# A change to a kernel

A Trainium2 kernel in raw Bass. Each change is traced through the code before it is run; then its result is given, and at the end why.

## The inputs

From the reference program:

~~~python
kernel_name = 'mk_gnn_resnorm_d2_gnn_r8_50bbb3'
~~~

The reference program's inputs, by name, type and shape:

~~~text
x: float32 [1250, 512]
src: int32 [20000]
dst: int32 [20000]
edge_attr_512: float32 [20000, 512]
L0_gnn_gate_W: float32 [512, 4]
L0_gnn_gate_b: float32 [4]
L0_gnn_Wl: float32 [4, 2, 512, 512]
L0_gnn_bl: float32 [4, 2, 512]
L0_gnn_Wr: float32 [4, 2, 512, 512]
L1_gnn_path_coeffs: float32 [64]
L1_gnn_path_indices: int32 [64, 3]
~~~

## The kernel

This version passes the check below. Parts that the changes do not touch are left out, as marked.

~~~python
import concourse.bass as bass
from concourse import mybir
from contextlib import ExitStack
from itertools import count
F32 = mybir.dt.float32
F32R = mybir.dt.float32r
BF16 = mybir.dt.bfloat16
FP16 = mybir.dt.float16
I32 = mybir.dt.int32
ALU = mybir.AluOpType
ACT = mybir.ActivationFunctionType
AX = mybir.AxisListType
P = 128
N = 1250
NT = (N + P - 1) // P
NP = NT * P
LAST = N - (NT - 1) * P
D = 512
KT = D // P
NE = 4
E = 20000
EP = 125
ET = E // EP
EXT, PATHS = 32, 64
BLK = 4
NB = (ET + BLK - 1) // BLK
TAIL = BLK
G = 8
NG = ET // G
PC = 16
NC = PATHS // PC
CW = PC * EXT
SPANS = [(0, 4), (4, 4), (8, 2)]
EPS = 1e-5
RANKS = 2
TR = (NP + 3 * (P - 1)) // P
SLOTS = RANKS * TR
RING = NT // 2
EXACT = 2048.0
ZV = 6
class Chain:
    def __init__(self, eng, sem):
        self.eng, self.sem, self.n = eng, sem, 0
    def __call__(self, ins, running=0):
        self.n += 1
        ins.then_inc(self.sem, 1)
        if self.n > running:
            self.eng.wait_ge(self.sem, self.n - running)
def experts_stage(nc, ctx, dram, keep):
    def sb(name, shape, dt=F32):
        return ctx.enter_context(nc.sbuf_tensor(name, shape, dt))
    def sem(name):
        return ctx.enter_context(nc.semaphore(name))
    with ExitStack() as first:
        XT = first.enter_context(nc.sbuf_tensor("XT", [P, KT, NP], F32))
    RH, RL = sb("RH", [P, RING, D], F32R), sb("RL", [P, RING, D], F32R)
    ring = nc.sbuf_base - 2 * RING * D * 4
    AGX = keep["shared"][:, :].rearrange("p (k n) -> p k n", k=KT)
    with ExitStack() as first:
        def sb1(name, shape, dt=F32):
            return first.enter_context(nc.sbuf_tensor(name, shape, dt))
        X = sb1("X", [P, NT, D])
        HH = sb1("HH", [P, NT, D], F32R)
        HL = sb1("HL", [P, NT, D], F32R)
        AT = sb1("AT", [P, NT, NP])
    ATR = AT[:, :, :].bitcast(F32R)
    H1 = sb("H1", [P, NE, NT, D])
    hidden_rows = nc.sbuf_base - NE * NT * D * 4
    W = sb("W", [P, NE, 2, KT, D])
# ... lines 70 to 73 left out
    with ExitStack() as first:
        INV = first.enter_context(nc.sbuf_tensor("INV", [P, NP], F32))
        AG1 = first.enter_context(nc.sbuf_tensor("AG1", [P, NP], F32))
    INVB = INV[:, :].bitcast(BF16)
    GLT = INV[0:NE, :]
    AROW = sb("AROW", [P, NP], F32R)
    ATS = sb("ATS", [P, NT, P], F32R)
    BB = sb("BB", [P, 2, D])
    BIASED1 = AG1[:, 0:2 * D].rearrange("p (a d) -> p a d", a=2)
    small = keep["shared"][:, :].rearrange("p (n d) -> p n d", d=D)
    AGN, AGT, OWT, BIASED = small[:, 0, :], small[:, 1, :].rearrange("p (k n) -> p k n", k=KT), small[:, 2, :].rearrange("p (k n) -> p k n", k=KT), small[:, 3, :]
    OWN, BASE = small[:, 4:6, :], small[:, 6:8, :]
    GW = sb("GW", [P, KT, NE])
    GB = sb("GB", [P, NE])
    GL = sb("GL", [P, NT, NE])
    RANK = sb("RANK", [P, NT, NE])
    GM = sb("GM", [P, NT])
    GX = sb("GX", [P, NT])
    STATS = sb("STATS", [P, 6])
    MV = sb("MV", [P, 2])
    RSTD = sb("RSTD", [P, 1])
# ... lines 95 to 114 left out
    ROWS = X[:, 0:5, :].rearrange("p t d -> p (t d)").rearrange("p (a n) -> p a n", a=2)
    blocks = sb("blocks", [1, 2, NT], I32)
    CH = sb("CH", [P, RANKS, NE, NT])
    CH16 = sb("CH16", [P, RANKS, NE, NT], BF16)
    SPREAD, PACKED = INVB[:, 0:NT * ET], INV[0:1, NT * ET // 2:]
    spare = AG1[:, 2 * D:]
    PLACE, TOTAL = (spare[:, i * RANKS * NE * NT:(i + 1) * RANKS * NE * NT].rearrange("p (r e t) -> p r e t", r=RANKS, e=NE) for i in range(2))
    RUN = spare[:, 2 * RANKS * NE * NT:2 * RANKS * NE * NT + RANKS * NE * (NT + 1)].rearrange("p (r e t) -> p r e t", r=RANKS, e=NE)
# ... lines 123 to 125 left out
    OFF = sb("OFF", [P, RANKS, NE])
    STEPS = sb("STEPS", [P, TR])
    HROW = sb("HROW", [P, NE])
    PICK = sb("PICK", [P, RANKS, NT, NE])
    WHERE = sb("WHERE", [P, RANKS, NT])
    WHEREI = sb("WHEREI", [P, RANKS, NT], I32)
    NODE = sb("NODE", [P, NT], I32)
    NODEF = sb("NODEF", [P, NT])
    LIST = sb("LIST", [P, SLOTS, 8], I32)
    ENTRY = sb("ENTRY", [P, RANKS, NT, 8], I32)
    SLOT = sb("SLOT", [1, RANKS, TR, NE])
    EXPERT = sb("EXPERT", [1, 2, SLOTS + 1], I32)
# ... lines 138 to 152 left out
    agg_ps, agg_read = sem("agg_ps"), sem("agg_read")
    rows_ps, rows_ready, rows_stored = sem("rows_ps"), sem("rows_ready"), [sem(f"rows_stored{i}") for i in range(2)]
    chosen_ready, places_ps, entries_ready = sem("chosen_ready"), sem("places_ps"), sem("entries_ready")
    list_made, list_cleared, listed, list_loaded = sem("list_made"), sem("list_cleared"), sem("listed"), sem("list_loaded")
    dense_ps, dense_read, h1_ready, h1_stored = sem("dense_ps"), sem("dense_read"), sem("h1_ready"), sem("h1_stored")
    arow_loaded, turned_ps, turned = sem("arow_loaded"), sem("turned_ps"), sem("turned")
    own_loaded, own_ps, own_read, base_loaded = [sem(f"own_loaded{i}") for i in range(2)], sem("own_ps"), sem("own_read"), sem("base_loaded")
    part_high, part_low, part_used = sem("part_high"), sem("part_low"), sem("part_used")
    near_read, nearT_ps, nearT_read = sem("near_read"), sem("nearT_ps"), sem("nearT_read")
    slot_ps, slot_read, row_ready, row_stored = sem("slot_ps"), keep["slot_read"], sem("row_ready"), [sem(f"row_stored{i}") for i in range(2)]
    slot_bias = [sem(f"slot_bias{i}") for i in range(2)]
    var_ready, std_ready, made = sem("var_ready"), sem("std_ready"), sem("made")
    waited_a, waited_v, waited_t = sem("waited_a1"), sem("waited_v1"), sem("waited_t1")
    chain_v, chain_p = sem("chain_v"), sem("chain_p")
    def hidden(e, s):
        return H1[:, bass.ds(e, 1), s, :].rearrange("p a d -> p (a d)")
    def experts_of(eng, regs, j, row=0):
        eng.load(regs, EXPERT[0:1, row, bass.ds(j, len(regs))])
        return [eng.snap(r, min_val=0, max_val=NE - 1) for r in regs]
    def slots(eng, body):
        for rank in range(RANKS):
            body(rank * TR, 0, rank - 1 if rank else None)
            body(rank * TR + 1, 1, rank)
            with eng.Fori(1, TR // 2 - rank) as turn:
                body(rank * TR + turn * 2, 0, rank)
                body(rank * TR + turn * 2 + 1, 1, rank)
        body(SLOTS - 2, 0, RANKS - 1)
        body(SLOTS - 1, 1, RANKS - 1, True)
    def sync_program(sp):
        def weights(e, l):
            for side, name in enumerate(("Wl", "Wr")):
                sp.dma_start(W[:, NE - 1 - e, side, :, :], dram[name][e, l, :, :].rearrange("(k p) o -> p k o", p=P)).then_inc(w_loaded[e], 16)
        def bias(slot, e, l):
            sp.dma_start(BB[:, slot, :], dram["bl"][e, l, :].partition_broadcast(P)).then_inc(bias_loaded[slot], 16)
        sp.dma_start(keep["src"][:, :], dram["srcT"]).then_inc(idx_loaded, 16)
        sp.dma_start(dst, dram["dstT"]).then_inc(idx_loaded, 16)
        sp.dma_start(keep["path"][:, :], dram["paths"].rearrange("(a n) -> a n", a=1)).then_inc(idx_loaded, 16)
        for (t0, nt), loaded in zip(SPANS, x_loaded):
            whole = min(nt, NT - 1 - t0)
# ... lines 192 to 220 left out
        for j in range(SLOTS):
# ... lines 222 to 224 left out
            if j >= TR + 2 and j < TR + 2 + G:
                t = j - TR - 2
                sp.dma_start(keep["x2"][0:EP, t, :], dram["edge_attr"][t * EP:(t + 1) * EP, :]).then_inc(keep["x2_loaded"], 16)
            sp.dma_start(BB[:, j % 2, :], dram["bl"][bass.ds(e, 1), 1, :].rearrange("e d -> (e d)").partition_broadcast(P)).then_inc(slot_bias[j % 2], 16)
        for loaded in slot_bias:
            sp.wait_ge(loaded, 16 * TR)
    def gpsimd_program(pool):
        step = Chain(pool, chain_p)
        nc.gpsimd.memset(X[:, NT - 1, :], 0.0).then_inc(x_zeroed, 1)
        nc.gpsimd.iota(iota32, [[1, NP]], base=0, channel_multiplier=0).then_inc(iota_i, 1)
        nc.gpsimd.memset(ones16[:, :], 1.0)
        nc.gpsimd.memset(zero16[:, :], 0.0)
        nc.gpsimd.memset(before16[:, :], 1.0)
        step(nc.gpsimd.memset(ident[:, :], 0.0))
        nc.gpsimd.affine_select(out=ident[:, :], in_=ident[:, :], compare_op=ALU.not_equal, fill=1.0,
                                base=0, pattern=[[-1, P]], channel_multiplier=1).then_inc(consts, 1)
        nc.gpsimd.affine_select(out=before16[:, :], in_=before16[:, :], compare_op=ALU.is_gt, fill=0.0,
                                base=0, pattern=[[1, P]], channel_multiplier=-1)
        nc.gpsimd.iota(NODE[:, :], [[P, NT]], base=0, channel_multiplier=1)
        step(nc.gpsimd.memset(LIST[:, :, :], 0))
        nc.gpsimd.memset(LIST[:, :, 2:3], NP).then_inc(list_made, 1)
        pool.wait_ge(list_cleared, 16)
        pool.wait_ge(entries_ready, 1)
        for r in range(RANKS):
            for t in range(NT):
                nc.gpsimd.indirect_dma_start(out=dram["list"], out_offset=bass.IndirectOffsetOnAxis(ap=WHEREI[:, r, t:t + 1], axis=0),
                                             in_=ENTRY[:, r, t, :], in_offset=None).then_inc(listed, 16)
        def fetch(out, rows, j, column, loaded):
            nc.gpsimd.indirect_dma_start(out=out, out_offset=None, in_=rows,
                                         in_offset=bass.IndirectOffsetOnAxis(ap=LIST[:, j, column:column + 1], axis=0)).then_inc(loaded, 16)
        def write(j):
            pool.wait_ge(row_ready, j + 1)
            nc.gpsimd.indirect_dma_start(out=dram["once"] if j < TR else dram["x_mid"], out_offset=bass.IndirectOffsetOnAxis(ap=LIST[:, j, 2:3], axis=0),
                                         in_=BASE[:, j % 2, :], in_offset=None).then_inc(row_stored[j % 2], 16)
        def base(j):
            if j > 1:
                pool.wait_ge(row_stored[j % 2], 16 * (j // 2))
            if j == TR:
                pool.wait_ge(row_stored[1], 16 * (TR // 2))
            fetch(BASE[:, j % 2, :], dram["x"] if j < TR else dram["once"], j, 0, base_loaded)
        pool.wait_ge(list_loaded, 16)
        for stored in rows_stored:
            pool.wait_ge(stored, 16 * (NT // 2))
        fetch(AROW[:, :], dram["counts"].bitcast(F32R), 0, 0, arow_loaded)
        pool.wait_ge(h1_stored, 16 * NE * NT)
        for j in range(2):
            fetch(OWN[:, j, :], dram["hidden"], j, 1, own_loaded[j])
        base(0)
        for j in range(SLOTS):
            if j + 1 < SLOTS:
                pool.wait_ge(turned_ps, j + 1)
                fetch(AROW[:, :], dram["counts"].bitcast(F32R), j + 1, 0, arow_loaded)
            if 0 < j < SLOTS - 1:
                pool.wait_ge(own_ps, j)
                fetch(OWN[:, (j + 1) % 2, :], dram["hidden"], j + 1, 1, own_loaded[(j + 1) % 2])
            if j > 0:
                write(j - 1)
                base(j)
            if j == 1:
                nc.gpsimd.memset(keep["zrow16"][:, :], 0.0).then_inc(keep["zeroed"], 1)
            if 1 < j < NT + 2:
                w = j - 2
                step(nc.gpsimd.iota(keep["numbers"][:, :], [[1, P]], base=w * P, channel_multiplier=0))
                step(nc.gpsimd.tensor_copy(keep["iota_w"][:, w * P:(w + 1) * P], keep["numbers"][:, :]))
        pool.sem_inc(keep["iota_ready"], 1)
        write(SLOTS - 1)
        for stored in row_stored:
            pool.wait_ge(stored, 16 * TR)
    def scalar_program(act):
        n = 0
        for t0, nt in SPANS:
            for k in range(KT):
# ... lines 297 to 308 left out
        with act.Fori(0, NT // 2) as turn:
            for half in range(2):
                w = turn * 2 + half
                act.wait_ge(window_ps, w + 1)
                nc.scalar.copy(degf[:, bass.ds(w * P, P)], ps[:, half * 4 + 2, 2 * P:3 * P]).then_inc(degrees_read, 1)
                for b, (t0, nt) in enumerate(SPANS):
                    last = nc.scalar.copy(AT[:, t0:t0 + nt, bass.ds(w * P, P)], ps[:, half * 4 + b, 0:nt * P].rearrange("p (t n) -> p t n", n=P))
                last.then_inc(window_read, 1)
        def counts_rows(w):
            act.wait_ge(rows_ps, w + 1)
            if w > 1:
                act.wait_ge(rows_stored[w % 2], 16 * (w // 2))
            for b, (t0, nt) in enumerate(SPANS):
                last = nc.scalar.copy(ROWS[:, w % 2, t0 * P:(t0 + nt) * P], ps[:, b, 0:nt * P])
            last.then_inc(rows_ready, 1)
# ... lines 324 to 335 left out
        regs = [act.alloc_register(f"expert_a{i}") for i in range(2)]
        def high(j, e, s):
            if s >= RING:
                act.wait_ge(part_used, j * NT + s - RING + 1)
            act.sem_inc(waited_a, 1)
            nc.scalar.copy(RH[:, s % RING, :], hidden(e, s)).then_inc(part_high, 1)
        def high_of_next(j, e, s):
            act.wait_ge(part_used, j * NT + RING + s + 1)
            act.sem_inc(waited_a, 1)
            nc.scalar.copy(RH[:, s, :], hidden(e, s)).then_inc(part_high, 1)
        def turned_rows(j):
            act.wait_ge(turned_ps, j + 1)
            act.sem_inc(waited_a, 1)
            for b, (t0, nt) in enumerate(SPANS):
                last = nc.scalar.copy(ATS[:, t0:t0 + nt, :], ps[:, 5 + b, 0:nt * P].rearrange("p (t n) -> p t n", n=P))
            last.then_inc(turned, 1)
        def own_rows(j):
            act.wait_ge(own_ps, j + 1)
            act.sem_inc(waited_a, 1)
            nc.scalar.copy(OWT, ps[:, 4, :].rearrange("p (k n) -> p k n", n=P)).then_inc(own_read, 1)
        act.wait_ge(entries_ready, 1)
        act.sem_inc(waited_a, 1)
# ... lines 358 to 363 left out
        def slot(j, half, before, last=False):
# ... lines 365 to 382 left out
        def root(j):
            act.wait_ge(var_ready, j - TR + 1)
            act.sem_inc(waited_a, 1)
            nc.scalar.activation(RSTD[:, :], RSTD[:, :], ACT.Sqrt).then_inc(std_ready, 1)
        slots(act, slot)
        root(SLOTS - 1)
    def vector_program(dve):
        step = Chain(dve, chain_v)
        dve.wait_ge(idx_loaded, 48)
        nc.vector.tensor_copy(srcF[:, 0:ET], keep["src"][:, :])
        nc.vector.memset(srcF[:, ET:], 0.0)
        nc.vector.memset(keep["dstF"][:, ET:], -1.0)
        nc.vector.tensor_scalar(keep["path"][:, :], keep["path"][:, :], EXT, None, ALU.mult)
# ... lines 396 to 436 left out
        def groups_windows():
            row = INV[0:1, :]
            gp3 = row[:, 0:NT * NG].rearrange("p (w g) -> p w g", w=NT)
            step(nc.vector.tensor_reduce(gp3, keep["present"][:, :, :].rearrange("p w (g k) -> p w g k", k=G), AX.X, ALU.max))
            step(nc.vector.tensor_scalar(row[:, 500:500 + NT], STEPS[0:1, 0:NT], 1.0 / P, None, ALU.mult))
            first_and_end(gp3.rearrange("p w g -> p g w"), NT, NG, keep["windows"][:, :, 0], keep["windows"][:, :, 1], row[:, 500:500 + NT], row[:, 520:520 + NT], row[:, 540:540 + NG], row[:, 560:560 + NG], row[:, 600:600 + NT * NG])
        for i in range(len(SPANS)):
            dve.wait_ge(x_loaded[i], 32 if i == len(SPANS) - 1 else 16)
        dve.wait_ge(high_ready, 1)
        def logits():
            dve.wait_ge(gate_loaded, 48)
            dve.wait_ge(gate_ps, 1)
            step(nc.vector.tensor_tensor(GL[:, :, :], ps[:, 7, 0:NT * NE].rearrange("p (t e) -> p t e", e=NE), GB[:, :].unsqueeze(1).broadcast_to([P, NT, NE]), ALU.add))
            dve.sem_inc(logits_read, 1)
# ... lines 451 to 521 left out
        def flags():
            for j in range(G):
                last = nc.vector.memset(weight[:, j:j + 1], float(2 ** j))
            step(last)
            step(nc.vector.tensor_tensor(spread, keep["present"][:, :, :].rearrange("p w (g k) -> p w g k", k=G), weight.unsqueeze(1).unsqueeze(1).broadcast_to([1, NT, NG, G]), ALU.mult))
            step(nc.vector.tensor_reduce(packed, spread, AX.X, ALU.add))
            step(nc.vector.memset(keep["bits"], 0))
            step(nc.vector.tensor_copy(keep["bits"][:, :, 0:NT].rearrange("p g w -> p w g"), packed))
            dve.sem_inc(keep["bits_ready"], 1)
            step(nc.vector.tensor_scalar(keep["dstF"][:, :], keep["dstF"][:, :], -1.0, None, ALU.mult))
            dve.sem_inc(keep["negated"], 1)
# ... lines 533 to 535 left out
        with dve.Fori(0, NT) as w:
            lo = dve.value_load(blocks[0:1, 0, bass.ds(w, 1)], min_val=0, max_val=ET - 1)
            steps = dve.value_load(blocks[0:1, 1, bass.ds(w, 1)], min_val=1, max_val=NB)
            with dve.Fori(0, steps) as b:
# ... lines 540 to 543 left out
                for j in range(BLK):
                    dve.wait_ge(oh_free, at * BLK + j + 1)
                    nc.vector.tensor_scalar(ohs[0:EP, j, :], iota16[0:EP, :], srcF[:, bass.ds(first + j, 1)], None, ALU.is_equal)
                    nc.vector.tensor_scalar(ohd[0:EP, j, :], iota16[0:EP, bass.ds(w * P, P)], keep["dstF"][:, bass.ds(first + j, 1)], None, ALU.is_equal).then_inc(oh_ready, 1)
                dve.reg_add(done, done, 1)
            nc.vector.tensor_tensor(HL[:, bass.ds(w, 1), :], X[:, bass.ds(w, 1), :], HH[:, bass.ds(w, 1), :].bitcast(F32), ALU.subtract).then_inc(low_ready, 1)
        step(nc.vector.tensor_copy(keep["present"][:, :, :], cnt))
        dve.wait_ge(degrees_read, NT - 1)
# ... lines 552 to 582 left out
        regs = [dve.alloc_register(f"expert_v{i}") for i in range(2)]
        def low(j, e, s):
            dve.wait_ge(part_high, j * NT + s + 1)
            dve.sem_inc(waited_v, 1)
            nc.vector.tensor_tensor(RL[:, s % RING, :], hidden(e, s), RH[:, s % RING, :].bitcast(F32), ALU.subtract).then_inc(part_low, 1)
        def finish(rank, j, half):
# ... lines 589 to 591 left out
            def made_by(n):
                dve.wait_ge(made, at + n)
                dve.sem_inc(waited_v, 1)
            def biased():
                dve.wait_ge(slot_ps, j + 1)
                dve.sem_inc(waited_v, 1)
                dve.wait_ge(slot_bias[half], 8 * (j - half) + 16)
                dve.sem_inc(waited_v, 1)
                nc.vector.tensor_tensor(BIASED, ps[:, half, :], BB[:, half, :], ALU.add).then_inc(made, 1)
            def above():
                made_by(1)
                dve.sem_inc(slot_read, 1)
                nc.vector.tensor_scalar(BIASED, BIASED, 0.0, None, ALU.max).then_inc(made, 1)
            def added():
                made_by(2)
                dve.wait_ge(base_loaded, 16 * (j + 1))
                dve.sem_inc(waited_v, 1)
                nc.vector.scalar_tensor_tensor(row, BIASED, mine[:, 3:4].bitcast(F32), row, ALU.mult, ALU.add).then_inc(row_ready if rank == 0 else made, 1)
            def spread():
                made_by(3)
                nc.vector.bn_stats(STATS[:, :], row).then_inc(made, 1)
            def mean():
                made_by(4)
                nc.vector.bn_aggr(MV[:, :], STATS[:, :]).then_inc(made, 1)
            def variance():
                made_by(5)
                nc.vector.tensor_scalar(RSTD[:, :], MV[:, 1:2], EPS, None, ALU.add).then_inc(var_ready, 1)
            def inverse():
                dve.wait_ge(std_ready, j - TR + 1)
                dve.sem_inc(waited_v, 1)
                nc.vector.reciprocal(RSTD[:, :], RSTD[:, :]).then_inc(made, 1)
            def normalized():
                made_by(6)
                nc.vector.tensor_scalar(row, row, MV[:, 0:1], RSTD[:, 0:1], ALU.subtract, ALU.mult).then_inc(row_ready, 1)
# ... lines 626 to 629 left out
        def slot(j, half, before, last=False):
# ... lines 631 to 640 left out
            if before is not None:
                dve.wait_ge(nearT_ps, j)
                dve.sem_inc(waited_v, 1)
            nc.vector.tensor_scalar(AGN, ps[:, 2, :], LIST[:, bass.ds(j, 1), :].rearrange("p a c -> p (a c)")[:, 4:5].bitcast(F32), None, ALU.mult).then_inc(near_read, 1)
            for s in range(RING):
                if norms:
# ... lines 647 to 653 left out
    def tensor_program(pe):
# ... lines 655 to 660 left out
        for i, (t0, nt) in enumerate(SPANS):
            pe.wait_ge(x_loaded[i], 32 if i == len(SPANS) - 1 else 16)
            for k in range(KT):
                if n >= 2:
# ... lines 665 to 679 left out
        def window(w, half):
# ... lines 681 to 684 left out
            with pe.Fori(0, steps) as blk:
                at = pe.snap(done, min_val=0, max_val=NT * NB)
                for j in range(BLK):
                    pe.wait_ge(oh_ready, at * BLK + j + 1)
                    for s in range(NT):
                        nc.tensor.matmul(ps[:, half * 4 + s // 4, (s % 4) * P:(s % 4 + 1) * P], ohs[0:EP, j, s * P:(s + 1) * P], ohd[0:EP, j, :], start=False, stop=False, skip_group_check=True)
                    nc.tensor.matmul(ps[:, half * 4 + 2, 2 * P:3 * P], ones16[0:EP, :], ohd[0:EP, j, :], start=False, stop=False, skip_group_check=True).then_inc(oh_free, 1)
                pe.reg_add(done, done, 1)
            for b, width in enumerate((4 * P, 4 * P, 3 * P)):
# ... lines 694 to 706 left out
        def sum_rows(k, bank, t0, nt, counts, dt):
            for s in range(NT):
                for part in (HH, HL):
                    mm = nc.tensor.matmul(ps[:, bank, 0:nt * P], part[:, s, k * P:(k + 1) * P].bitcast(dt), counts[:, s, t0 * P:(t0 + nt) * P], start=(s == 0 and part is HH), stop=(s == NT - 1 and part is HL))
            mm.then_inc(agg_ps, 1)
        def aggregate(t0, nt, n, k):
            if n >= 4:
                pe.wait_ge(agg_read, n - 3)
            elif n == 3:
                pe.wait_ge(logits_read, 1)
            with pe.If(beyond < 1):
                sum_rows(k, 4 + n % 4, t0, nt, ATR, F32R)
            with pe.If(beyond > 0):
                sum_rows(k, 4 + n % 4, t0, nt, AT, F32)
        def turn_counts(w):
            def blocks_of(counts, one):
                for s in range(NT):
                    mm = nc.tensor.matmul(ps[:, s // 4, s % 4 * P:(s % 4 + 1) * P], counts[:, s, w * P:(w + 1) * P], one, start=True, stop=True)
                mm.then_inc(rows_ps, 1)
            if w > 0:
                pe.wait_ge(rows_ready, w)
            with pe.If(beyond < 1):
                blocks_of(ATR, identr[:, :])
            with pe.If(beyond > 0):
                blocks_of(AT, ident[:, :])
# ... lines 732 to 761 left out
        regs = [pe.alloc_register(f"expert_t{i}") for i in range(1)]
        def turn_row(j):
            def blocks_of(counts, one):
                for s in range(NT):
                    mm = nc.tensor.matmul(ps[:, 5 + s // 4, s % 4 * P:(s % 4 + 1) * P], counts[:, s * P:(s + 1) * P], one, start=True, stop=True)
                mm.then_inc(turned_ps, 1)
            pe.wait_ge(arow_loaded, 16 * (j + 1))
            pe.sem_inc(waited_t, 1)
            with pe.If(beyond < 1):
                blocks_of(AROW, identr[:, :])
            with pe.If(beyond > 0):
                blocks_of(AROW[:, :].bitcast(F32), ident[:, :])
        def turn_own(j, half):
            pe.wait_ge(own_loaded[half], 8 * (j - half) + 16)
            pe.sem_inc(waited_t, 1)
            for k in range(KT):
                mm = nc.tensor.transpose(ps[:, 4, k * P:(k + 1) * P], OWN[:, half, k * P:(k + 1) * P], ident[:, :])
            mm.then_inc(own_ps, 1)
        def near(j, tiles):
            def rows_of(dt):
                for s in tiles:
                    pe.wait_ge(part_low, j * NT + s + 1)
                    pe.sem_inc(waited_t, 1)
                    for part in (RH, RL):
                        mm = nc.tensor.matmul(ps[:, 2, :], ATS[:, s, :].bitcast(dt), part[:, s % RING, :].bitcast(dt), start=(s == 0 and part is RH), stop=(s == NT - 1 and part is RL))
                    mm.then_inc(part_used, 1)
            with pe.If(beyond < 1):
                rows_of(F32R)
            with pe.If(beyond > 0):
                rows_of(F32)
        def slot(j, half, before, last=False):
            e, = experts_of(pe, regs, j, 1)
            bank = ps[:, half, :]
            def product(side, k):
                own = (AGT, OWT)[side]
                weights = W[:, bass.ds(e, 1), side, k, :].rearrange("p a d -> p (a d)")
                return nc.tensor.matmul(bank, own[:, k, :], weights, start=(side == 1 and k == 0), stop=(side == 0 and k == KT - 1))
            def first_half():
                if isinstance(j, int) and j == TR:
                    pe.wait_ge(w_loaded[NE - 1], 64)
                pe.wait_ge(own_read, j + 1)
                pe.sem_inc(waited_t, 1)
                if not isinstance(j, int) or j > 1:
                    pe.wait_ge(slot_read, j - 1)
                    pe.sem_inc(waited_t, 1)
                for k in range(KT // 2):
                    product(1, k)
# ... lines 809 to 840 left out
def messages_stage(nc, ctx, dram, keep):
    def sem(name):
        return ctx.enter_context(nc.semaphore(name))
    def at(name, shape, dt, offset):
        return nc.alloc_sbuf_tensor_at(name, shape, dt, offset=offset)
    ring, hidden, weights, behind = keep["places"]
    KB16 = G * D * 4
    S = at("S", [P, 2, 2, G, P], F32, ring)
    SQ = at("SQ", [P, G // 2, P], BF16, ring + KB16)
    IDX = at("IDX", [P, 2, G], I32, ring + KB16 + G // 2 * P * 2)
    SUM = at("SUM", [P, NT, PATHS * EXT], F32, hidden)
    PR = [at("PR0", [P, G, CW], F32, weights), at("PR1", [P, G, CW], F32, behind)]
    X1 = [at("X10", [P, G, D], F32, weights + 2 * KB16), at("X11", [P, G, D], F32, weights + KB16)]
    X2 = [keep["x2"], keep["shared"][:, 0:G * D].rearrange("p (g d) -> p g d", d=D)]
    ROW = at("ROW", [P, NT, D], F32, weights + 2 * KB16)
# ... lines 856 to 859 left out
    STATS = sq.bitcast(F32)[:, 0:6 * NT].rearrange("p (t s) -> p t s", s=6)
    MV = sq.bitcast(F32)[:, 6 * NT:8 * NT].rearrange("p (t s) -> p t s", s=2)
    RSTD, SHIFT = (sq.bitcast(F32)[:, i * NT:(i + 1) * NT] for i in (8, 9))
    HALVES = (range(0, NT // 2), range(NT // 2, NT))
    LATE = NT - 2
    def out_tiles(t0, n):
        return PR[t0 // G][:, t0 % G:t0 % G + n, :]
    ps = keep["ps"]
    x2_loaded = [keep["x2_loaded"], sem("x2_loaded1")]
    x1_loaded = [sem(f"x1_loaded{i}") for i in range(2)]
    idx_ready, waited_p, waited_v, waited_a, waited_t = (sem(name) for name in ("idx_ready", "waited_p", "waited_v", "waited_a", "waited_t"))
    zeroed, first_zeroed, sum_zeroed = keep["zeroed"], sem("first_zeroed"), sem("sum_zeroed")
    iota_ready, negated, bits_ready = keep["iota_ready"], keep["negated"], keep["bits_ready"]
    products_ready = sem("products_ready")
    head_loaded, head_ready = sem("head_loaded"), sem("head_ready")
    seeded, chunk_done, stored, cleared = sem("seeded"), sem("chunk_done"), sem("stored"), sem("cleared")
    squares, squares_read, first_ready = sem("squares"), sem("squares_read"), sem("first_ready")
    extra_ready, extra_ps, extra_stored = sem("extra_ready"), sem("extra_ps"), sem("extra_stored")
    res_loaded, out_stored = sem("res_loaded"), sem("out_stored")
    scaled = sem("scaled")
    summed, spread_done, means_done = ([sem(f"{name}{i}") for i in range(2)] for name in ("summed", "spread_done", "means_done"))
    var_ready, std_ready, rstd_done, scales_ready = (sem(name) for name in ("var_readyb", "std_readyb", "rstd_done", "scales_ready"))
    out_first, out_middle, out_late = sem("out_first"), sem("out_middle"), sem("out_late")
    PAIRS = NT * NG * NC
    first_bank, other_bank = ps[:, 0:NC, :], ps[:, NC:2 * NC, :]
    def windows_of(eng, regs, g):
        eng.load(regs, keep["windows"][0:1, bass.ds(g, 1), :].rearrange("p a k -> p (a k)"))
    def bounds(eng, regs):
        return eng.snap(regs[0], min_val=0, max_val=NT - 1), eng.snap(regs[1], min_val=1, max_val=NT)
    def groups(eng, body):
        with eng.Fori(0, NG // 2) as turn:
            for half in range(2):
                body(turn * 2 + half, half, turn)
    def sync_program(sp):
        def load(g, half):
            sp.wait_ge(products_ready, (g + 1) * NC)
            sp.dma_start(X2[half][0:EP, :, :], dram["edge_attr"][bass.ds(g * (G * EP), G * EP), :].rearrange("(g p) d -> p g d", p=EP)).then_inc(x2_loaded[half], 16)
        sp.wait_ge(x1_loaded[0], 16 * (G // 2))
        load(1, 1)
        with sp.Fori(1, NG // 2) as turn:
            for half in range(2):
                load(turn * 2 + half, half)
        sp.wait_ge(products_ready, (NG + 1) * NC)
        sp.dma_start(ROW[:, :, :], dram["x_mid"][0:NP, :].rearrange("(t p) d -> p t d", p=P)).then_inc(res_loaded, 16)
        def store(t0, nt, ready, n):
            sp.wait_ge(ready, n)
            sp.dma_start(dram["out"][t0 * P:(t0 + nt) * P, :].rearrange("(t p) d -> p t d", p=P), out_tiles(t0, nt)).then_inc(out_stored, 16)
# ... lines 907 to 910 left out
    def gpsimd_program(pool):
        def gather(g, half):
            pool.wait_ge(products_ready, (g + 1) * NC)
            nc.gpsimd.tensor_copy(IDX[0:EP, half, :], keep["src"][:, bass.ds(g * G, G)]).then_inc(idx_ready, 1)
            pool.wait_ge(idx_ready, g)
            pool.sem_inc(waited_p, 1)
            for j in range(G):
                nc.gpsimd.indirect_dma_start(out=X1[half][0:EP, j, :], out_offset=None, in_=dram["x_mid"],
                                             in_offset=bass.IndirectOffsetOnAxis(ap=IDX[0:EP, half, j:j + 1], axis=0)).then_inc(x1_loaded[half], 16)
        for j in [*range(G // 2, G), *range(G // 2)]:
            nc.gpsimd.indirect_dma_start(out=X1[0][0:EP, j, :], out_offset=None, in_=dram["x_mid"],
                                         in_offset=bass.IndirectOffsetOnAxis(ap=keep["src"][0:EP, j:j + 1], axis=0)).then_inc(head_loaded if j >= G // 2 else x1_loaded[0], 16)
        gather(1, 1)
        with pool.Fori(1, NG // 2) as turn:
            for half in range(2):
                gather(turn * 2 + half, half)
    def vector_program(dve):
        dve.sem_inc(chunk_done, 2)
# ... lines 929 to 932 left out
        def load_paths(c):
            regs = [dve.alloc_register(f"path_off{next(made)}") for _ in range(2 * PC)]
            dve.load(regs, keep["path"][0:1, c * 2 * PC:(c + 1) * 2 * PC])
            return [dve.snap(r, True, min_val=0, max_val=D - EXT) for r in regs]
        paths, made = [None], count()
        def multiply(c, half, off, tiles, between=None):
            for j in range(PC):
                ins = nc.vector.tensor_tensor(PR[c % 2][0:EP, tiles, j * EXT:(j + 1) * EXT], X1[half][0:EP, tiles, bass.ds(off[j], EXT)], X2[half][0:EP, tiles, bass.ds(off[PC + j], EXT)], ALU.mult)
                if between:
                    ins.then_inc(products_ready, 1) if j == PC - 1 else None
                    between(j)
            return ins
        off = load_paths(0)
        dve.wait_ge(head_loaded, 16 * (G // 2))
        dve.wait_ge(x2_loaded[0], 16 * G)
        multiply(0, 0, off, slice(G // 2, G)).then_inc(head_ready, 1)
        dve.wait_ge(x1_loaded[0], 16 * (G // 2))
        multiply(0, 0, off, slice(0, G // 2)).then_inc(products_ready, 1)
        def products(g, half, turn, between=None):
            for c in range(NC):
                off = paths[0]
                def chunk():
                    if between and c == NC - 1:
                        between(-1)
                    dve.wait_ge(chunk_done, g * NC + c + 1)
                    dve.sem_inc(waited_v, 1)
                    if c == 0:
                        dve.wait_ge(x1_loaded[half], turn * (16 * G) + 16 * (G if half else G // 2))
                        dve.wait_ge(x2_loaded[half], turn * 16 + (16 if half else 16 * G))
                    if between and c == NC - 1:
                        multiply(c, half, off, slice(0, G), between)
                    else:
                        multiply(c, half, off, slice(0, G)).then_inc(products_ready, 1)
                if (half, c) == (0, 0) and not isinstance(turn, int):
                    with dve.If(turn > 0):
                        off = load_paths(0)
                        chunk()
                        dve.sem_inc(waited_v, 1)
                elif (half, c) == (0, 0):
                    off = load_paths(0)
                    chunk()
                else:
                    chunk()
                if (half, c) != (1, NC - 1):
                    paths[0] = load_paths((c + 1) % NC)
        with dve.Fori(0, NG // 2 - 1) as turn:
            for half in range(2):
# ... lines 980 to 982 left out
        LEAD = EARLY + PC // 2
        def load_segs(n):
            regs = [dve.alloc_register(f"seg_off{n + i}") for i in range(4)]
            dve.load(regs, keep["path"][0:1, 2 * PATHS + n:2 * PATHS + n + 4])
            segs[n:n + 4] = [dve.snap(r, True, min_val=0, max_val=D - EXT) for r in regs]
        def add(i, n):
            rows = slice(HALVES[i].start, HALVES[i].stop)
            if n > 0:
                dve.wait_ge(summed[i], n)
            dve.wait_ge(scaled, n + 1)
            seg = ROW[:, rows, bass.ds(segs[n], EXT)]
            nc.vector.tensor_tensor(seg, SUM[:, rows, n * EXT:(n + 1) * EXT], seg, ALU.add).then_inc(summed[i], 1)
        def first_rows(j):
            if j < 0:
                dve.wait_ge(res_loaded, 16)
                for n in range(EARLY):
                    add(0, n)
                load_segs(8)
            elif j % 2:
                add(0, EARLY + j // 2)
            if j == PC - 4:
                load_segs(12)
# ... lines 1005 to 1013 left out
        def spread(i, t):
            if t == HALVES[i].start:
                dve.wait_ge(summed[i], PATHS)
            nc.vector.bn_stats(STATS[:, t, :], ROW[:, t, :]).then_inc(spread_done[i], 1)
        def mean(i, t):
            dve.wait_ge(spread_done[i], t - HALVES[i].start + 1)
            nc.vector.bn_aggr(MV[:, t, :], STATS[:, t, :]).then_inc(means_done[i], 1)
        def variance(i, here):
            dve.wait_ge(means_done[i], NT // 2)
            nc.vector.tensor_scalar(RSTD[:, here], MV[:, here, 1], EPS, None, ALU.add).then_inc(var_ready, 1)
        def inverse(i, here):
            dve.wait_ge(std_ready, i + 1)
            nc.vector.reciprocal(RSTD[:, here], RSTD[:, here]).then_inc(rstd_done, 1)
        def shift(i, here):
            dve.wait_ge(rstd_done, i + 1)
            nc.vector.scalar_tensor_tensor(SHIFT[:, here], MV[:, here, 0], -1.0, RSTD[:, here], ALU.mult, ALU.mult).then_inc(scales_ready, 1)
        def normalize(i):
            tiles = HALVES[i]
            here = slice(tiles.start, tiles.stop)
            for t in tiles:
                yield spread(i, t)
            for t in tiles:
                yield mean(i, t)
            yield variance(i, here)
            yield inverse(i, here)
            yield shift(i, here)
# ... lines 1040 to 1044 left out
        for _ in normalize(1):
# ... lines 1046 to 1048 left out
    def scalar_program(act):
        made, extras, ahead_g, other = (act.alloc_register(name) for name in ("made_a", "extras_a", "ahead_g", "other_a"))
# ... lines 1051 to 1054 left out
        def second_of(span):
            act.reg_add(other, span[0], 1)
            return act.snap(other, min_val=1, max_val=NT - 1)
# ... lines 1058 to 1071 left out
        def group_onehots(g, slot):
            lo, hi = bounds(act, span[slot])
            with act.If(hi - lo > 1):
                with act.If(hi - lo < 3):
                    onehot(g, second_of(span[slot]), slot, 1)
                act.reg_add(made, made, 0)
            onehot(g, lo, slot, 0)
            act.sem_inc(first_ready, 1)
# ... lines 1080 to 1089 left out
        def columns(w, c):
            return SUM[:, bass.ds(w, 1), c * CW:(c + 1) * CW].rearrange("p a n -> p (a n)")
        def store(k, c, slot):
            lo, hi = bounds(act, span[slot])
            act.wait_ge(chunk_done, k + 3)
            act.sem_inc(waited_a, 1)
            with act.If(hi - lo > 1):
                with act.If(hi - lo < 3):
                    nc.scalar.copy(columns(second_of(span[slot]), c), other_bank[:, c, :])
                act.reg_add(made, made, 0)
            nc.scalar.copy(columns(lo, c), first_bank[:, c, :]).then_inc(stored, 1)
            act.wait_ge(stored, k + 1)
            act.sem_inc(waited_a, 1)
        def seed(c, slot):
            lo, hi = bounds(act, span[slot])
            with act.If(hi - lo > 1):
                with act.If(hi - lo < 3):
                    nc.scalar.copy(other_bank[:, c, :], columns(second_of(span[slot]), c))
                act.reg_add(made, made, 0)
            nc.scalar.copy(first_bank[:, c, :], columns(lo, c)).then_inc(seeded, 1)
# ... lines 1110 to 1123 left out
        def factors(c):
            for n in range(c * PC, (c + 1) * PC):
                columns_of = SUM[:, :, n * EXT:(n + 1) * EXT]
                nc.scalar.activation(columns_of, columns_of, ACT.Identity, scale=keep["coef"][:, n:n + 1]).then_inc(scaled, 1)
# ... lines 1128 to 1166 left out
        for half in range(2):
# ... lines 1168 to 1170 left out
        for i, tiles in enumerate((HALVES[0], range(LATE, NT))):
# ... lines 1172 to 1175 left out
            for t in tiles:
                nc.scalar.activation(out_tiles(t, 1)[:, 0, :], ROW[:, t, :], ACT.Identity, bias=SHIFT[:, t:t + 1], scale=RSTD[:, t:t + 1]).then_inc(out_late if i else out_first, 1)
        act.wait_ge(out_late, 2)
        nc.scalar.dma_start(dram["out"][(NT - 1) * P:N, :], out_tiles(NT - 1, 1)[0:LAST, 0, :]).then_inc(out_stored, 16)
    def tensor_program(pe):
# ... lines 1181 to 1187 left out
        def flags_of(g, half):
            lo, hi = bounds(pe, span[half])
            pe.load(flags[half], bits[0:1, bass.ds(g, 1), bass.ds(lo, 2)].rearrange("p a k -> p (a k)"))
        def window(g, c, bank, half, which, flags):
            late = half == 0 and c == 0
            here = pe.snap(flags, min_val=0, max_val=2 ** G - 1)
            for tiles in (range(G // 2, G), range(G // 2 - 1, -1, -1)):
                if late and 0 in tiles:
                    pe.wait_ge(products_ready, (g + 2) * NC + c + 1)
                    pe.sem_inc(waited_t, 1)
                with pe.If(here % 2 ** (G // 2) > 0 if 0 in tiles else here >= 2 ** (G // 2)):
# ... lines 1199 to 1203 left out
        def sums(g, half, turn):
            lo, hi = bounds(pe, span[half])
            for c in range(NC):
                pe.wait_ge(first_ready, g + 1)
                pe.wait_ge(seeded, g * NC + c + 1)
                if half == 0 and c == 0:
                    pe.wait_ge(head_ready, 1)
                    with pe.If(turn > 0):
                        pe.wait_ge(products_ready, (g + 2) * NC + c + 1)
                        pe.sem_inc(waited_t, 1)
                else:
                    pe.wait_ge(products_ready, (g + 2) * NC + c + 1)
                    pe.sem_inc(waited_t, 1)
                with pe.If(hi - lo > 1):
                    with pe.If(hi - lo < 3):
                        window(g, c, other_bank[:, c, :], half, 1, flags[half][1])
                    with pe.If(hi - lo > 2):
                        with pe.Fori(lo + 1, hi) as w:
                            pe.load([other], bits[0:1, bass.ds(g, 1), bass.ds(w, 1)].rearrange("p a k -> p (a k)"))
                            pe.wait_ge(extra_ready, pe.snap(extras, min_val=0, max_val=PAIRS) + 1)
                            pe.sem_inc(waited_t, 1)
                            window(g, c, other_bank[:, c, :], half, 1, other).then_inc(extra_ps, 1)
# ... lines 1226 to 1250 left out
def gnn_kernel(nc, x, srcT, dstT, edge_attr, gate_W, gate_b, Wl, bl, Wr, coeffs, paths, out):
    ctx = ExitStack()
    with ctx:
        x_mid = nc.dram_tensor("x_mid", (NP + 1, D), F32, kind="Internal").ap()
        once = nc.dram_tensor("once", (NP + 1, D), F32, kind="Internal").ap()
        counts = nc.dram_tensor("counts", (NP, NP), F32, kind="Internal").ap()
        hidden = nc.dram_tensor("hidden", (NE * NP, D), F32, kind="Internal").ap()
        lists = nc.dram_tensor("lists", (SLOTS * P, 8), I32, kind="Internal").ap()
        dram = dict(x=x, srcT=srcT, dstT=dstT, edge_attr=edge_attr, gate_W=gate_W, gate_b=gate_b,
                    Wl=Wl, bl=bl, Wr=Wr, coeffs=coeffs, paths=paths, out=out, x_mid=x_mid,
                    once=once, counts=counts, hidden=hidden, list=lists)
        keep = {}
        for name, shape, dt in (("src", [EP, ET], I32),
# ... lines 1264 to 1266 left out
            keep[name] = ctx.enter_context(nc.sbuf_tensor(name + "_kept", shape, dt))
        keep["shared"] = ctx.enter_context(nc.sbuf_tensor("shared_kept", [P, KT * NP], F32))
# ... lines 1269 to 1273 left out
        keep["ps"] = ctx.enter_context(nc.psum_tensor("ps", [P, 8, D], F32))
        for name in ("x2_loaded", "zeroed", "iota_ready", "negated", "bits_ready", "slot_read"):
            keep[name] = ctx.enter_context(nc.semaphore(name + "_kept"))
# ... lines 1277 to 1280 left out
        def _(sp):
            first[0](sp)
            second[0](sp)
        @block.gpsimd
        def _(pool):
            first[1](pool)
            second[1](pool)
        @block.scalar
        def _(act):
            first[2](act)
            second[2](act)
        @block.vector
        def _(dve):
            first[3](dve)
            second[3](dve)
        @block.tensor
        def _(pe):
            first[4](pe)
            second[4](pe)
def kernel(x, src, dst, edge_attr_512, L0_gnn_gate_W, L0_gnn_gate_b, L0_gnn_Wl, L0_gnn_bl, L0_gnn_Wr,
# ... lines 1301 to 1305 left out
    paths = np.asarray(L1_gnn_path_indices)
# ... lines 1307 to 1317 left out
    args = [nc.dram_tensor(f"in_{k}", a.shape, mybir.dt.from_np(a.dtype), kind="ExternalInput").ap() for k, a in arrays.items()]
    out = nc.dram_tensor("out_dram", (N, D), F32, kind="ExternalOutput").ap()
# ... lines 1320 to 1323 left out
~~~

## The check

Each version is built for the chip and then run in the instruction-level simulator with its race detector on. The run must end, and the outputs must be finite and agree with the reference within bounds. A version can fail by a data race, a semaphore race, a deadlock, NaN or inf, wrong values, a read of memory that it has not written, or a refusal by the build. The simulator fills memory that was never written with NaN and refuses most reads of bytes that still belong to an earlier tile.

## Change 1, to the kernel above

~~~diff
--- before.py
+++ after.py
@@ -277,9 +277,12 @@
             if 0 < j < SLOTS - 1:
                 pool.wait_ge(own_ps, j)
                 fetch(OWN[:, (j + 1) % 2, :], dram["hidden"], j + 1, 1, own_loaded[(j + 1) % 2])
-            if j > 0:
+            if j == TR:
                 write(j - 1)
                 base(j)
+            elif j > 0:
+                base(j)
+                write(j - 1)
             if j == 1:
                 nc.gpsimd.memset(keep["zrow16"][:, :], 0.0).then_inc(keep["zeroed"], 1)
             if 1 < j < NT + 2:
@@ -871,7 +874,7 @@
     zeroed, first_zeroed, sum_zeroed = keep["zeroed"], sem("first_zeroed"), sem("sum_zeroed")
     iota_ready, negated, bits_ready = keep["iota_ready"], keep["negated"], keep["bits_ready"]
     products_ready = sem("products_ready")
-    head_loaded, head_ready = sem("head_loaded"), sem("head_ready")
+    head_loaded, middle_loaded, head_ready = sem("head_loaded"), sem("middle_loaded"), sem("head_ready")
     seeded, chunk_done, stored, cleared = sem("seeded"), sem("chunk_done"), sem("stored"), sem("cleared")
     squares, squares_read, first_ready = sem("squares"), sem("squares_read"), sem("first_ready")
     extra_ready, extra_ps, extra_stored = sem("extra_ready"), sem("extra_ps"), sem("extra_stored")
@@ -894,7 +897,7 @@
         def load(g, half):
             sp.wait_ge(products_ready, (g + 1) * NC)
             sp.dma_start(X2[half][0:EP, :, :], dram["edge_attr"][bass.ds(g * (G * EP), G * EP), :].rearrange("(g p) d -> p g d", p=EP)).then_inc(x2_loaded[half], 16)
-        sp.wait_ge(x1_loaded[0], 16 * (G // 2))
+        sp.wait_ge(x1_loaded[0], 16 * (G // 4))
         load(1, 1)
         with sp.Fori(1, NG // 2) as turn:
             for half in range(2):
@@ -917,9 +920,9 @@
             for j in range(G):
                 nc.gpsimd.indirect_dma_start(out=X1[half][0:EP, j, :], out_offset=None, in_=dram["x_mid"],
                                              in_offset=bass.IndirectOffsetOnAxis(ap=IDX[0:EP, half, j:j + 1], axis=0)).then_inc(x1_loaded[half], 16)
-        for j in [*range(G // 2, G), *range(G // 2)]:
+        for j in [*range(G // 2, G), *range(G // 4, G // 2), *range(G // 4)]:
             nc.gpsimd.indirect_dma_start(out=X1[0][0:EP, j, :], out_offset=None, in_=dram["x_mid"],
-                                         in_offset=bass.IndirectOffsetOnAxis(ap=keep["src"][0:EP, j:j + 1], axis=0)).then_inc(head_loaded if j >= G // 2 else x1_loaded[0], 16)
+                                         in_offset=bass.IndirectOffsetOnAxis(ap=keep["src"][0:EP, j:j + 1], axis=0)).then_inc(head_loaded if j >= G // 2 else middle_loaded if j >= G // 4 else x1_loaded[0], 16)
         gather(1, 1)
         with pool.Fori(1, NG // 2) as turn:
             for half in range(2):
@@ -946,8 +949,18 @@
         dve.wait_ge(head_loaded, 16 * (G // 2))
         dve.wait_ge(x2_loaded[0], 16 * G)
         multiply(0, 0, off, slice(G // 2, G)).then_inc(head_ready, 1)
-        dve.wait_ge(x1_loaded[0], 16 * (G // 2))
-        multiply(0, 0, off, slice(0, G // 2)).then_inc(products_ready, 1)
+        next_rows = [dve.alloc_register(f"next_off{j}") for j in range(PC)]
+        def load_next_rows():
+            dve.load(next_rows, keep["path"][0:1, 2 * PC:3 * PC])
+        def load_next_paths():
+            regs = [dve.alloc_register(f"path_off{next(made)}") for _ in range(PC)]
+            dve.load(regs, keep["path"][0:1, 3 * PC:4 * PC])
+            return [dve.snap(r, True, min_val=0, max_val=D - EXT) for r in next_rows + regs]
+        load_next_rows()
+        dve.wait_ge(middle_loaded, 16 * (G // 4))
+        multiply(0, 0, off, slice(G // 4, G // 2))
+        dve.wait_ge(x1_loaded[0], 16 * (G // 4))
+        multiply(0, 0, off, slice(0, G // 4)).then_inc(products_ready, 1)
         def products(g, half, turn, between=None):
             for c in range(NC):
                 off = paths[0]
@@ -957,7 +970,7 @@
                     dve.wait_ge(chunk_done, g * NC + c + 1)
                     dve.sem_inc(waited_v, 1)
                     if c == 0:
-                        dve.wait_ge(x1_loaded[half], turn * (16 * G) + 16 * (G if half else G // 2))
+                        dve.wait_ge(x1_loaded[half], turn * (16 * G) + 16 * (G if half else G // 4))
                         dve.wait_ge(x2_loaded[half], turn * 16 + (16 if half else 16 * G))
                     if between and c == NC - 1:
                         multiply(c, half, off, slice(0, G), between)
@@ -967,7 +980,10 @@
                     with dve.If(turn > 0):
                         off = load_paths(0)
                         chunk()
+                        load_next_rows()
                         dve.sem_inc(waited_v, 1)
+                    paths[0] = load_next_paths()
+                    continue
                 elif (half, c) == (0, 0):
                     off = load_paths(0)
                     chunk()
~~~

### Trace

1. The diff in order.
 - Pool slot loop: for `j > 0` except `j == TR`, `base(j)` moves ahead of `write(j - 1)`. This touches `BASE`, `base_loaded`, `row_stored`, `row_ready`, DRAM `x`, `once` and `x_mid`.
 - A new semaphore `middle_loaded`.
 - The sync `load(1, 1)` gate falls from `16 * (G // 2)` = 64 to `16 * (G // 4)` = 32 on `x1_loaded[0]`.
 - The first eight gathers split 4, 2, 2 over `head_loaded`, `middle_loaded`, `x1_loaded[0]`.
 - Vector opening: `next_rows` registers, two helpers, and the second multiply cut into tiles 2..3 and 0..1.
 - `products`: the offset for `x1_loaded[0]` becomes 32.
 - `products`: for `(0, 0)` with a runtime turn, offsets of the next chunk come from `load_next_paths`, followed by `continue`.

2. Constants. NT = 10, NP = 1280, TR = (1280 + 381) // 128 = 12, SLOTS = 24, RING = 5, G = 8, NG = 20, NC = 4.

3. Does the moved `base(j)` overwrite a `BASE` half whose write-out is unfinished? `base(j)` waits `row_stored[j % 2]` at `16 * (j // 2)`.
 - j = 2: 16, which is write(0), issued in trip 1 after `base(1)`.
 - j = 3: `row_stored[1]` at 16, write(1), issued in trip 2.
 - j = 13: 96, writes 1, 3, ..., 11.
 - j = 23: `row_stored[1]` at 176, writes 1 to 21, eleven of them.
 Every awaited write is issued a trip earlier, so there is no cycle, and the full count means that the half has been drained. The buffer reuse holds.

4. Does phase two read `once` too early? At j = 12 the old order is kept: `write(11)`, then `base(12)` waiting `row_stored[0]` at 96 and `row_stored[1]` at 96. All twelve writes into `once` have landed. Later writes go to `x_mid`, so `base(13)` ahead of `write(12)` does not read a table being written. Closed.

5. Can two `base` gathers now be in flight together? All of them use one semaphore, through `fetch(BASE[:, j % 2, :], ..., base_loaded)`. The consumer is `dve.wait_ge(base_loaded, 16 * (j + 1))` in `added`.
 In the old order, `write(j - 1)` first waited `row_ready` at j. The vector engine raises that only after slot j-1 has passed `added`, hence after `base_loaded` reached `16 * j`. So `base(j-1)` had fully landed before `base(j)` was issued. That `row_ready` wait was the separation.

6. New order, first trips. `base(0)` is issued before the loop. At j = 0 the pool waits `turned_ps` at 1 and fetches `AROW`. At j = 1 it waits `turned_ps` at 2 and `own_ps` at 1, then issues `base(1)`, which has no wait because `j > 1` is false. Only afterwards comes `write(0)` with `row_ready` at 1. The printed bodies behind the two waits, `turn_row` and `turn_own`, wait on `arow_loaded` and `own_loaded`; neither waits on `base_loaded`. So `base(0)` may still be moving when `base(1)` starts.
 Slot 0's `added` waits for 16. The sixteen can be, for instance, 13 from `base(0)` and 3 from `base(1)`.

7. A middle trip, j = 6. `base(6)` waits `row_stored[0]` at 48, that is write(4), which rests on `row_ready` at 5, slot 4 finished. Slot 4 consumed `base_loaded` at 80, which covers bases 0 to 4. `base(5)` was issued in trip 5 and nothing in this wait says that it has landed. Slot 5's `added` waits for 96, and both `base(5)` and `base(6)` can supply the last sixteen. The last trip, j = 23, has the same shape: `base(22)` and `base(23)` against a wait for 368. Only j = 12 keeps the separation, through `write(11)`.

8. Does the shared pool queue order the two gathers? The Trainium skill's DMA page says that the engines finish independently, each posting its own +1, and that two DMAs in flight on one semaphore can satisfy the earlier one's wait before it has landed; it asks for one semaphore per in-flight slot. It also says that placing both on one queue is no substitute for a completion wait. `own_loaded`, `slot_bias` and `row_stored` are split by parity; `base_loaded` is not. Nothing in the printed text closes this.

9. Could left-out lines order it? Parts of the vector, tensor and scalar `slot` are missing. To close the gap, `turned_ps` at j+1 or `own_ps` at j would need to follow the vector's `added` of slot j-1. `added` follows `biased`, which waits `slot_ps` at j, the finished product of slot j-1. `own_ps` at j counts `turn_own(j - 1)`, which must precede that product because `OWT` feeds it through `own_read`; so this wait cannot carry the order. `turn_row(j)` must precede `near(j)`, which reads `ATS`; its printed body has no wait on the vector. An order through a hidden wait around it is conceivable but no printed line shows one.

10. Head split. Gathers 4..7 total 64 on `head_loaded`, 2..3 total 32 on `middle_loaded`, 0..1 total 32 on `x1_loaded[0]`. Vector waits are 64, 32, 32, each the whole of its group. Later `gather(2, 0)` adds 128, so turn 1 waits 128 + 32 = 160; the total matches. It is gated by `products_ready`, so it cannot fill the first 32.

11. Sync gate. `load(1, 1)` fills `X2[1]`, which lies on `shared`, where `BASE` and `OWN` lived. The two awaited gathers are issued after the pool's `row_stored` waits at `16 * TR`, so the last reader of `BASE` is done, as with the earlier 64.

12. Split multiply. Tiles 2..3 carry no increment; the last multiply over tiles 0..1 carries `products_ready`. The skill calls the vector queue strict FIFO. The tensor engine waits for that increment before tiles 3..0 (`if late and 0 in tiles`). Closed.

13. Registers. `load_paths(1)` reads path 32..63; `next_rows` reads 32..47 and `load_next_paths` 48..63, joined in the same order. On turn 0 the opening loads `next_rows`; on later turns the `If` reloads it after `chunk()`. The values agree. Sixteen further registers stay allocated; the Trainium skill does not say how many there are.

14. Weighing. The head split and path registers come out consistent. The reordered pool loop removes the only printed line that kept one `base` gather in flight per `base_loaded` count, starting at slots 0 and 1. The expected first report is the vector wait on `base_loaded` that increments of two gathers can meet; stale `BASE` reads would be its consequence. A hidden order around `turn_row` is the remaining doubt.

Verdict before the run: it fails with a semaphore race (chance of passing: 14 in 100).

### Result

The version failed with a data race.

~~~text
RaceCondition: Single-core race (core 0)
WRITE(once) without proper synchronization with prior op WRITE(once) that updates row_stored0 to 96, but this WRITE only waited on row_stored0 >= 80. Both are SDMA packets (numbered per (queue, engine) ring, over the whole run, in the order their producers registered them): prior is packets on SWDGE queue 0 (qPoolDynamic) engines 14,15 (#68 on engine 0); current is packets on SWDGE queue 0 (qPoolDynamic) engines 0,1,2,3,4,5,6,7,8,9,10,11,12,13,14,15 (#71 on engine 0): the two DMAs spray these bytes over their engines differently (or the simulator does not know which engine moves which byte of  [cut]
Prior Instruction I-970 :  PL DMACopy out=[dt.float32@once_set:[[512, 1281], [1, 512]]] in=[dt.float32@shared_kept_set+3072:[[5120, 128], [1, 512]], dt.int32@LIST_set+82:[[192, 128], [1, 1]], R[Pool_last_index_968]] queue=qPoolDynamic mode=Copy oob_is_err=True cce_op=AluOpType.bypass single_packet=False ant_dge_precooked=False  update:S[row_stored0]+=16
Current Instruction I-986 :  PL DMACopy out=[dt.float32@once_set:[[512, 1281], [1, 512]]] in=[dt.float32@shared_kept_set+3584:[[5120, 128], [1, 512]], dt.int32@LIST_set+90:[[192, 128], [1, 1]], R[Pool_last_index_984]] queue=qPoolDynamic mode=Copy oob_is_err=True cce_op=AluOpType.bypass single_packet=False ant_dge_precooked=False  update:S[row_stored1]+=16
~~~

## Trying a fix

LIST offsets 82 and 90 are 10*8+2 and 11*8+2: write(10) brings row_stored0 to 96 and write(11) follows; the best wait, 80, is base(10)'s. The text is cut; the shared bytes are likely padding row NP. Before, base(11) came after write(10); its full base_loaded count, awaited in added before row_ready 12, proved write(10) landed, since semaphore writes follow earlier writes of each engine. The moved base(j) lost that. Other trips wait for write(j-2) in base(j), but trip 12 and the closing write(23) do not wait for their predecessors. A wait in write covers both. Likewise base(j) is separated from base(j-1) by write(j-2), issued between them, except base(13), whose awaited write(11) precedes base(12). A base_loaded wait supplies that.

~~~diff
--- before.py
+++ after.py
@@ -255,7 +255,11 @@
         def write(j):
             pool.wait_ge(row_ready, j + 1)
+            if j > 0:
+                pool.wait_ge(row_stored[(j - 1) % 2], 16 * ((j + 1) // 2))
             nc.gpsimd.indirect_dma_start(out=dram["once"] if j < TR else dram["x_mid"], out_offset=bass.IndirectOffsetOnAxis(ap=LIST[:, j, 2:3], axis=0),
                                          in_=BASE[:, j % 2, :], in_offset=None).then_inc(row_stored[j % 2], 16)
         def base(j):
+            if j > 0:
+                pool.wait_ge(base_loaded, 16 * j)
             if j > 1:
                 pool.wait_ge(row_stored[j % 2], 16 * (j // 2))
~~~

write(11) now waits for row_stored[0] at 96 and write(23) for 192, each exactly the writes already issued. base(13) waits for base_loaded at 208, so two gathers cannot share one count. Every awaited DMA is issued earlier, so no cycle arises, and no memory or semaphore is added. The early base before the row_ready wait and the split head stay. The remaining risk is a fault in the unreached split head or path registers. Chance of passing: 80 in 100.

The patched version passed the check.

The pass confirms the wait of `write(11)` for 96; it tested neither the one for `write(23)` nor the `base_loaded` wait alone, and the patched version was not run on a chip. The patch cures the fault and gives up the overlap of `base(12)` with `base(13)`. "except base(13)" is false: `base(1)` has no such write; `turned_ps` at 2 covers it. The shared row `NP` rests on left-out lines.

## Why change 1 failed

The rule is on the Trainium skill's DMA page: a semaphore increment lands only after every earlier write of its engine, and SWDGE posts from all 16. Before the change that carried the order from each scatter to the next through the gather between them.

Harm on a chip is unclear: it needs a repeated destination row. Whether row `NP` matters, or other rows repeat, is not printed.

The trace in hindsight. No step compared the scatters into `once` with each other. Step 4 closed with "All twelve writes into `once` have landed", true for `base(12)` but not for `write(11)`, which stands before those waits. Step 3 checked only `BASE`.

Steps 6 to 9 and 14 named a fault that the page's ordering closes in every trip but one. Step 7's "nothing in this wait says that it has landed" is false for j = 6: `write(4)`, which `base(6)` awaits, was issued after `base(5)`. The same holds for j = 23, so "Only j = 12 keeps the separation" is false too. In step 6, `turned_ps` at 2 needs the `AROW` fetch for slot 1, issued after `base(0)`, so `base(0)` has landed before `base(1)`.

The exception is j = 13, which the trace did not single out: no printed wait ahead of `base(13)` shows that `base(12)` has landed, and slot 12's wait for 208 can be met by increments of both. The failing run stopped before trip 13, so no run showed this fault. The patched version closes it with the pool's wait for `base_loaded` at 208. Step 5 is right about the old order, where for j of 2 or more, except j = 12 with its extra `row_stored[1]` wait, `row_ready` was the only printed separation; the new order supplies the `write(j - 2)` wait in its place, except at j = 13.

To carry over. When a gather and a scatter swap places on one SWDGE queue, list each pair of consecutive scatters into the same DRAM tensor and find the completion wait between them, including at a special-cased trip and after the loop. A wait on a later DMA of that queue may have supplied that order, or may still close a suspected semaphore race.
